# A change to a kernel

A Trainium2 kernel in raw Bass. Each change is traced through the code before it is run; then its result is given, and at the end why.

## The inputs

From the reference program:

~~~python
kernel_name = 'mk_conv_preact_d2_conv_nhwc384_e450c2'
_drawn_inputs = setup_inputs
def setup_inputs(seed: int = 0):
    np.random.seed(seed)
    _w = jnp.asarray
    def _rec_inputs():
        import jax
        import jax.numpy as jnp
        _gk = jax.random.key(seed)
        x = 0.0001064 + 1 * jax.random.normal(jax.random.fold_in(_gk, 1), (2, 256, 256, 384), jnp.float32)
        return x
    x = _rec_inputs()
    def _L0_conv_setup():
        import jax, jax.numpy as jnp
        import numpy as np
        WINDOW = (1, 5, 20)
        FILL = 1.0
        def box_sum(x, axis, w):
            if w == 1:
                return x
            lo = w // 2
            hi = w - lo - 1
            xm = jnp.moveaxis(x, axis, -1)
            shp = xm.shape
            xr = xm.reshape(-1, 1, shp[-1])
            k = jnp.ones((1, 1, w), x.dtype)
            y = jax.lax.conv_general_dilated(xr, k, window_strides=(1,), padding=[(lo, hi)])
            return jnp.moveaxis(y.reshape(shp), -1, axis)
        key = jax.random.key(seed)
        x = jax.random.normal(key, (2, 256, 256, 384), dtype=jnp.float32)
        return {'x': x}
    _L0_conv_all = _L0_conv_setup()
    _L0_conv_in = {k: v for k, v in _L0_conv_all.items() if k in ()}
    del _L0_conv_all
    def _L1_conv_setup():
        import jax, jax.numpy as jnp
        import numpy as np
        WINDOW = (1, 5, 20)
        FILL = 1.0
        def box_sum(x, axis, w):
            if w == 1:
                return x
            lo = w // 2
            hi = w - lo - 1
            xm = jnp.moveaxis(x, axis, -1)
            shp = xm.shape
            xr = xm.reshape(-1, 1, shp[-1])
            k = jnp.ones((1, 1, w), x.dtype)
            y = jax.lax.conv_general_dilated(xr, k, window_strides=(1,), padding=[(lo, hi)])
            return jnp.moveaxis(y.reshape(shp), -1, axis)
        key = jax.random.key(seed)
        x = jax.random.normal(key, (2, 256, 256, 384), dtype=jnp.float32)
        return {'x': x}
    _L1_conv_all = _L1_conv_setup()
    _L1_conv_in = {k: v for k, v in _L1_conv_all.items() if k in ()}
    del _L1_conv_all
    return {
        "x": x,
    }
def setup_inputs(seed=0):
    import zlib
    import numpy as np
    out = dict(_drawn_inputs(seed))
    spreads = {}
    factors = {}
    for name, (base, spread) in spreads.items():
        noise = np.random.default_rng([zlib.crc32(name.encode()), seed]).standard_normal(out[name].shape)
        drawn = base * np.exp(spread * noise) if base else spread * noise
        out[name] = jnp.asarray(drawn.astype(out[name].dtype))
    for name, factor in factors.items():
        out[name] = (out[name] * factor).astype(out[name].dtype)
    return out
~~~

## The kernel

This version passes the check below. Parts that the changes do not touch are left out, as marked.

~~~python
from contextlib import ExitStack
import concourse.bass as bass
from concourse import mybir
from concourse.alu_op_type import AluOpType as ALU
F32 = mybir.dt.float32
ACT = mybir.ActivationFunctionType
P = 128
GROUPS = 32
EPS = 1e-5
W_BOX = 5
C_BOX = 20
C_LO = C_BOX // 2
C_HI = C_BOX - C_LO - 1
TILE_ROWS = 8
PAIRS = TILE_ROWS // 2
BODY = 2 * PAIRS
TINY = 2.0 ** -100
LN_SCALE = 2.0 ** 38
VAR_SCALE = 2.0 ** -40
LN2 = 0.6931471805599453
LN_TABLES = "natural_log_exp_and_others"
def similarity_layers_kernel(nc, x, out):
    B, H, W, C = x.shape
    HALVES = W // P
    KB = C // P
    CG = C // GROUPS
    SEGS = TILE_ROWS * HALVES
    PSEG = 2 * HALVES
    UNITS = 2 * KB
    TILES = H // TILE_ROWS
    NPAIR = H // 2
    LAYERS = 2
    PHASES = [(layer, b) for layer in range(LAYERS) for b in range(B)]
    NP_ = len(PHASES)
    assert W == 2 * P and C == 3 * P and TILES % 4 == 0 and B == 2 and TILES >= 8
    SPLIT = TILES // 2
    CUT = GROUPS // 2
    MID = SPLIT // 2
    UPFRONT = 2
    BESIDE = TILES - UPFRONT
    BESIDE_SPLIT = (SPLIT - UPFRONT) // 2
    BESIDE_END = BESIDE // 2
    REACH = W_BOX // 2
    WN = P + REACH
    HALF_COL = [0, P - REACH]
    c_span = [(max(0, P * k - C_HI), min(C, P * (k + 1) + C_LO)) for k in range(KB)]
    def tiles_of(t, b):
        return t[b].rearrange("h (j p) c -> p (h j) c", p=P)
    x1 = nc.dram_tensor("first_layer_out", x.shape, F32, kind="Internal").ap()
    source = [x, x1]
    target = [x1, out]
    with ExitStack() as ctx:
        def sb(name, shape, dt=F32):
            return ctx.enter_context(nc.sbuf_tensor(name, shape, dt))
        def sem(name):
            return ctx.enter_context(nc.semaphore(name))
# ... lines 57 to 59 left out
        y_out = [y_both[:, i * SEGS:(i + 1) * SEGS, :] for i in range(2)]
        stat_tiles = [x_in[0], x_in[1], y_out[0], y_out[1]]
        stat_pairs = [x_both, y_both]
        centred = [sb(f"centred{i}", [P, PSEG, C]) for i in range(2)]
        square = [sb(f"square{i}", [P, PSEG, C]) for i in range(2)]
        sT = [sb(f"sT{i}", [P, KB, 2 * W]) for i in range(2)]
        tT = [sb(f"tT{i}", [P, KB, 2 * W]) for i in range(2)]
        recip = [sb(f"recip{i}", [P, PSEG, C]) for i in range(2)]
        newton = sb("newton", [P, PSEG, C])
        beside = sb("beside", [P, SEGS, C])
        out_stats = sb("out_stats", [P, GROUPS, SPLIT * 6])
        beside_stats = sb("beside_stats", [P, GROUPS, SPLIT * 6])
        lane_mv = [sb(f"lane_mv{b}", [P, 2, GROUPS, 2]) for b in range(B)]
        stat_tmp = sb("stat_tmp", [P, 5, GROUPS])
# ... lines 74 to 76 left out
        rstd_col = [sb(f"rstd_col{i}", [P, KB]) for i in range(NP_)]
# ... lines 78 to 82 left out
        over_p = sb("over_p", [P, P])
        bias_ln = sb("bias_ln", [P, 1])
        bias_exp = sb("bias_exp", [P, 1])
        bias_var = sb("bias_var", [P, 1])
        bias_rstd = sb("bias_rstd", [P, 1])
        width_ps = [ctx.enter_context(nc.psum_tensor(f"width_ps{i}", [P, 2 * W], F32)) for i in range(3)]
        den_ps = [ctx.enter_context(nc.psum_tensor(f"den_ps{i}", [P, 512], F32)) for i in range(3)]
        num_ps = [ctx.enter_context(nc.psum_tensor(f"num_ps{i}", [P, 512], F32)) for i in range(2)]
        in_landed = [sem(f"in_landed{i}") for i in range(4)]
        out_landed = [sem(f"out_landed{i}") for i in range(2)]
        ones_set = sem("ones_set")
# ... lines 94 to 100 left out
        rows_centred = sem("rows_centred")
        rows_squared = sem("rows_squared")
        width_done = sem("width_done")
        width_taken = sem("width_taken")
        den_done = sem("den_done")
        num_done = sem("num_done")
        log_done = sem("log_done")
        recip_done = sem("recip_done")
        den_used = sem("den_used")
        num_used = sem("num_used")
        ratio_done = sem("ratio_done")
        rows_out = sem("rows_out")
        stats_done = sem("stats_done")
        dve_chain = sem("dve_chain")
        means_asked = sem("means_asked")
        means_given = sem("means_given")
        log_asked = sem("log_asked")
        log_given = sem("log_given")
        mean_ready = sem("mean_ready")
        params_ready = sem("params_ready")
        def pairs_before(ph):
            return ph * NPAIR
        def in_phase(ph, p):
            return (ph + 1, p - NPAIR) if isinstance(p, int) and p >= NPAIR else (ph, p)
        def is_opening(ph, p, n):
            return ph == 0 and isinstance(p, int) and p < n
        def looped(eng, n, body, peeled, cuts=()):
            calls = {at: call for at, call in cuts}
            starts = sorted({0, n} | set(calls) | {p for p in peeled} | {p + 1 for p in peeled if p + 1 < n})
            for lo, hi in zip(starts, starts[1:]):
                if calls.get(lo) is not None:
                    calls[lo]()
                if lo in peeled:
                    body(lo, lo)
                elif hi > lo:
                    with eng.Fori(lo, hi) as i:
                        body(i, lo)
        def finish_pair(ph):
            return BESIDE_END * BODY if ph == 0 else BODY
        chunk = GROUPS // PAIRS
        with nc.Block() as block:
# ... lines 142 to 206 left out
            def loads_before(ph):
                return TILES // 4 + ph * (TILES // 2)
            @block.gpsimd
            def _(pool):
# ... lines 211 to 236 left out
                def centre(ph, p, i, e):
# ... lines 238 to 242 left out
                    if not (ph == 0 and isinstance(p, int) and p < 2):
                        pool.wait_ge(width_done, (ph * NPAIR + p - 1) * UNITS)
                    nc.gpsimd.tensor_tensor(centred[e % 2][:], x_in[slot][:, g * PSEG:(g + 1) * PSEG, :],
                                            mean_row[ph % 2][:].unsqueeze(1).to_broadcast([P, PSEG, C]),
                                            ALU.subtract).then_inc(rows_centred, 1)
                def add_ratio(ph, p, i, e):
                    slot, g = e // PAIRS, e % PAIRS
                    pool.wait_ge(ratio_done, ph * NPAIR + p + 1)
                    nc.gpsimd.tensor_tensor(y_out[slot][:, g * PSEG:(g + 1) * PSEG, :],
                                            x_in[slot][:, g * PSEG:(g + 1) * PSEG, :],
                                            y_out[slot][:, g * PSEG:(g + 1) * PSEG, :],
                                            ALU.subtract).then_inc(rows_out, 1)
                centre(0, 0, 0, 0)
                pool.wait_ge(params_ready, 1)
                centre(0, 1, 0, 1)
                for ph in range(NP_):
# ... lines 259 to 276 left out
            def _(act):
                act.preload_act_table_set(LN_TABLES)
                act.wait_ge(constants_ready, 1)
                def finish_logs(ph):
                    n = ph + 1
                    act.wait_ge(log_asked, n)
                    nc.scalar.activation(stat_tmp[:, 3, :], stat_tmp[:, 2, :], ACT.Ln, bias=bias_var[:],
                                         scale=VAR_SCALE).then_inc(log_given, 1)
                    act.wait_ge(log_given, 2 * n - 1)
                    nc.scalar.activation(stat_tmp[:, 4, :], stat_tmp[:, 3, :], ACT.Exp, bias=bias_rstd[:],
                                         scale=-0.5).then_inc(log_given, 1)
                def squares(ph, p, par, half):
                    if half == 0:
                        act.wait_ge(rows_centred, ph * NPAIR + p + 1)
                        if not is_opening(ph, p, 2):
                            act.wait_ge(width_done, (ph * NPAIR + p - 1) * UNITS)
                    h = slice(half * 2, half * 2 + 2)
                    nc.scalar.activation(square[par][:, h, :], centred[par][:, h, :], ACT.Square
                                         ).then_inc(rows_squared, 1)
                def take(ph, p, par, k, is_t):
                    u = 2 * k + is_t
                    if u == 0:
                        if isinstance(p, int) and p == 0:
                            act.wait_ge(params_ready, ph + 1)
                        if not is_opening(ph, p, 2):
                            act.wait_ge(num_done, (ph * NPAIR + p - 1) * PSEG)
                    act.wait_ge(width_done, (ph * NPAIR + p) * UNITS + u + 1)
                    src = width_ps[u % 3][:]
                    if is_t:
                        nc.scalar.activation(tT[par][:, k, :], src, ACT.Copy, scale=rvar_col[ph][:, k:k + 1]
                                             ).then_inc(width_taken, 1)
                    else:
                        nc.scalar.activation(sT[par][:, k, :], src, ACT.Square, scale=rstd_col[ph][:, k:k + 1]
                                             ).then_inc(width_taken, 1)
                def invert(ph, p, par, i):
                    base = ph * NPAIR
                    if i == 0 and not is_opening(ph, p, 2):
                        act.wait_ge(ratio_done, base + p - 1)
                    act.wait_ge(den_done, (base + p) * PSEG + i + 1)
                    nc.scalar.activation(recip[par][:, i, :], den_ps[i % 3][:, 0:C], ACT.Ln, bias=bias_ln[:],
                                         scale=LN_SCALE).then_inc(log_done, 1)
                    act.wait_ge(log_done, (base + p) * PSEG + i + 1)
                    nc.scalar.activation(recip[par][:, i, :], recip[par][:, i, :], ACT.Exp, bias=bias_exp[:],
                                         scale=-1.0).then_inc(recip_done, 1)
                def step(ph, p, par):
                    (ph1, p1), (ph2, p2) = in_phase(ph, p + 1), in_phase(ph, p + 2)
                    for what in ("S0", "L0", "T0", "L1", "S1", "Q0", "T1", "L2", "Q1", "S2", "T2", "L3"):
                        n = int(what[1])
                        if what[0] == "L":
                            invert(ph, p, par, n)
                        elif what[0] == "Q":
                            if ph2 < NP_:
                                squares(ph2, p2, par, n)
                        elif ph1 < NP_:
                            take(ph1, p1, 1 - par, n, int(what[0] == "T"))
                finish_logs(0)
                for half in range(2):
                    squares(0, 0, 0, half)
                for k in range(KB):
                    take(0, 0, 0, k, 0)
                    take(0, 0, 0, k, 1)
                    if k < 2:
                        squares(0, 1, 1, k)
                for ph in range(NP_):
                    def pairs(i, lo):
                        step(ph, i * 2, 0)
                        step(ph, i * 2 + 1, 1)
                    looped(act, NPAIR // 2, pairs, [0, NPAIR // 2 - 1],
                           [(finish_pair(ph) // 2, lambda: finish_logs(ph + 1))] if ph + 1 < NP_ else [])
            @block.tensor
            def _(pe):
                pe.wait_ge(bands_ready, 1)
                pe.wait_ge(constants_ready, 1)
                def finish_part(ph, part):
                    pe.wait_ge(means_asked, 3 * ph + part)
                    if part < 3:
                        for half in range(2):
                            last = nc.tensor.matmul(num_ps[part - 1][:, 0:GROUPS], over_p[:],
                                                    stat_two[:, 2 * (part - 1), half, :],
                                                    start=(half == 0), stop=(half == 1))
                    else:
                        for k in range(KB):
                            last = nc.tensor.transpose(den_ps[2][:, P * k:P * (k + 1)],
                                                       rstd_row[:, P * k:P * (k + 1)], identity[:])
                    last.then_inc(means_given, 1)
                def width_unit(ph, p, par, k, is_t):
                    u = 2 * k + is_t
                    if u == 0:
                        pe.wait_ge(rows_centred, ph * NPAIR + p + 1)
                    if u == 1:
                        pe.wait_ge(rows_squared, (ph * NPAIR + p + 1) * 2)
                    if not (is_opening(ph, p, 1) and u < 3):
                        pe.wait_ge(width_taken, (ph * NPAIR + p) * UNITS + u - 2)
                    data = square[par] if is_t else centred[par]
                    band = band_wc if is_t else band_w
                    bank = width_ps[u % 3]
                    for r in range(2):
                        for j in range(HALVES):
                            at = r * W + HALF_COL[j]
                            last = nc.tensor.matmul(bank[:, at:at + WN], data[:, r * 2 + j, P * k:P * (k + 1)],
                                                    band[:, j, :], start=(r == 0 and j == 0),
                                                    stop=(r == 1 and j == 1), skip_group_check=True)
                    last.then_inc(width_done, 1)
                def channel_unit(ph, p, par, i, is_num):
                    seg = (ph * NPAIR + p) * PSEG + i
                    if i == 0 and not is_num:
                        pe.wait_ge(width_taken, (ph * NPAIR + p + 1) * UNITS)
                    if is_num:
                        bank, data = num_ps[i % 2], sT[par]
                        if not (is_opening(ph, p, 1) and i < 2):
                            pe.wait_ge(num_used, seg - 1)
                    else:
                        bank, data = den_ps[i % 3], tT[par]
                        if not (is_opening(ph, p, 1) and i < 3):
                            pe.wait_ge(den_used, seg if i == 0 else seg - 2 if i == 3 else seg - 3)
                    at = (i // 2) * W + (i % 2) * P
                    for k in range(KB):
                        lo, hi = c_span[k]
                        last = nc.tensor.matmul(bank[:, lo:hi], data[:, k, at:at + P], band_c[k][:],
                                                start=(k == 0), stop=(k == KB - 1), skip_group_check=True)
                    last.then_inc(num_done if is_num else den_done, 1)
                def step(ph, p, par):
                    ph1, p1 = in_phase(ph, p + 1)
                    finishing = ph + 1 < NP_ and isinstance(p, int) and p == finish_pair(ph)
                    for what in ("S0", "F1", "D0", "F2", "T0", "D1", "S1", "F3", "N0", "T1", "D2", "S2", "N1", "T2",
                                 "D3", "N2", "N3"):
                        n = int(what[1])
                        if what[0] == "F":
                            if finishing:
                                finish_part(ph + 1, n)
                        elif what[0] in "DN":
                            if what == "D2" and finishing:
                                pe.wait_ge(params_ready, ph + 2)
                            channel_unit(ph, p, par, n, what[0] == "N")
                        elif ph1 < NP_:
                            width_unit(ph1, p1, 1 - par, n, int(what[0] == "T"))
                for part in (1, 2):
                    finish_part(0, part)
                for k in range(KB):
                    width_unit(0, 0, 0, k, 0)
                    if k == 0:
                        finish_part(0, 3)
                    width_unit(0, 0, 0, k, 1)
                pe.wait_ge(params_ready, 1)
                for ph in range(NP_):
                    def pairs(i, lo):
                        step(ph, i * 2, 0)
                        step(ph, i * 2 + 1, 1)
# ... lines 425 to 427 left out
            def _(dve):
                links = [0]
                def link(instruction):
                    links[0] += 1
                    instruction.then_inc(dve_chain, 1)
                    dve.wait_ge(dve_chain, links[0])
# ... lines 434 to 444 left out
                def measure(tile, groups, stats, column):
                    for g in groups:
                        last = nc.vector.bn_stats(stats[:, g, bass.ds(column * 6, 6)],
                                                  tile[:, :, CG * g:CG * (g + 1)])
                    return last
                def lane_totals(b, half, groups, stats):
                    for g in groups:
                        last = nc.vector.bn_aggr(lane_mv[b][:, half, g, :], stats[:, g, :])
                    link(last)
# ... lines 454 to 477 left out
                for d in range(REACH):
                    for j, col in ((0, d), (1, WN - 1 - d)):
                        last = nc.vector.tensor_scalar(band_wc[:, j, col:col + 1], band_w[:, j, col:col + 1],
                                                       float(REACH + 1 + d), None, ALU.mult)
                last.then_inc(bands_ready, 1)
                def ask_means(ph):
                    nc.vector.tensor_copy(stat_two[:, 0, :, :], lane_mv[PHASES[ph][1]][:, :, :, 0]
                                          ).then_inc(means_asked, 1)
                def finish(ph):
                    b = PHASES[ph][1]
                    asked, logs = 3 * ph, ph + 1
                    mean_l, var_l = lane_mv[b][:, :, :, 0], lane_mv[b][:, :, :, 1]
                    dve.wait_ge(means_given, asked + 1)
                    mean = num_ps[0][:, 0:GROUPS]
                    link(nc.vector.tensor_tensor(stat_two[:, 1, :, :], mean_l,
                                                 mean.unsqueeze(1).to_broadcast([P, 2, GROUPS]), ALU.subtract))
                    link(nc.vector.tensor_tensor(stat_two[:, 1, :, :], stat_two[:, 1, :, :], stat_two[:, 1, :, :],
                                                 ALU.mult))
                    nc.vector.tensor_tensor(stat_two[:, 2, :, :], stat_two[:, 1, :, :], var_l, ALU.add
                                            ).then_inc(means_asked, 1)
                    nc.vector.tensor_copy(mean_row[ph % 2][:].rearrange("p (g c) -> p g c", c=CG),
                                          mean.unsqueeze(2).to_broadcast([P, GROUPS, CG])
                                          ).then_inc(mean_ready, 1)
                    dve.wait_ge(means_given, asked + 2)
                    nc.vector.tensor_copy(stat_tmp[:, 2, :], num_ps[1][:, 0:GROUPS]).then_inc(log_asked, 1)
                    dve.wait_ge(log_asked, logs)
                    link(nc.vector.tensor_scalar(stat_tmp[:, 0, :], stat_tmp[:, 2, :], EPS, None, ALU.add))
                    dve.wait_ge(log_given, 2 * logs)
                    link(nc.vector.tensor_tensor(stat_tmp[:, 1, :], stat_tmp[:, 4, :], stat_tmp[:, 4, :], ALU.mult))
                    link(nc.vector.tensor_tensor(stat_tmp[:, 1, :], stat_tmp[:, 1, :], stat_tmp[:, 0, :], ALU.mult))
                    link(nc.vector.tensor_scalar(stat_tmp[:, 1, :], stat_tmp[:, 1, :], -0.5, 1.5, ALU.mult, ALU.add))
                    link(nc.vector.tensor_tensor(stat_tmp[:, 1, :], stat_tmp[:, 1, :], stat_tmp[:, 4, :], ALU.mult))
                    nc.vector.tensor_copy(rstd_row[:].rearrange("p (g c) -> p g c", c=CG),
                                          stat_tmp[:, 1, :].unsqueeze(2).to_broadcast([P, GROUPS, CG])
                                          ).then_inc(means_asked, 1)
                    dve.wait_ge(means_given, asked + 3)
                    link(nc.vector.tensor_copy(rstd_col[ph][:], den_ps[2][:, 0:C].rearrange(
                        "p (k n) -> p k n", n=P)[:, :, 0]))
                    nc.vector.tensor_tensor(rvar_col[ph][:], rstd_col[ph][:], rstd_col[ph][:], ALU.mult
                                            ).then_inc(params_ready, 1)
                    dve.wait_ge(params_ready, ph + 1)
                def approach(ph, p, par, i):
                    dve.wait_ge(recip_done, (ph * NPAIR + p) * PSEG + i + 1)
                    if i == 0 and not is_opening(ph, p, 1):
                        dve.wait_ge(ratio_done, ph * NPAIR + p)
                    nc.vector.scalar_tensor_tensor(newton[:, i, :], den_ps[i % 3][:, 0:C], TINY,
                                                   recip[par][:, i, :], ALU.add, ALU.mult).then_inc(den_used, 1)
                def weigh(ph, p, par, i):
                    dve.wait_ge(num_done, (ph * NPAIR + p) * PSEG + i + 1)
                    nc.vector.scalar_tensor_tensor(recip[par][:, i, :], num_ps[i % 2][:, 0:C], TINY,
                                                   recip[par][:, i, :], ALU.add, ALU.mult).then_inc(num_used, 1)
                def divide(ph, i, p, e):
                    slot, g = e // PAIRS, e % PAIRS
                    dve.wait_ge(num_used, (ph * NPAIR + p + 1) * PSEG)
                    dve.wait_ge(den_used, (ph * NPAIR + p + 1) * PSEG)
                    if g == 0 and not is_opening(ph, p, BODY):
                        dve.wait_ge(out_landed[slot], (ph * (TILES // 2) + i) * 16)
                    nc.vector.scalar_tensor_tensor(y_out[slot][:, g * PSEG:(g + 1) * PSEG, :], newton[:], 2.0,
                                                   recip[e % 2][:], ALU.subtract, ALU.mult).then_inc(ratio_done, 1)
                def measure_output(ph, i, lo, e):
                    q, early = e % PAIRS, e < PAIRS
                    quarter = range(q * chunk, (q + 1) * chunk)
                    layer, b = PHASES[ph]
                    if ph == 0 and lo == 0 and early:
                        if q == 0:
                            return
                        if q == 1:
                            dve.wait_ge(in_landed[3], (TILES // 4 + 1) * 16)
                        last = measure(y_out[1], range((q - 1) * chunk, GROUPS if q == 3 else q * chunk),
                                       beside_stats, 1)
                        if q == 3:
                            link(last)
                        return
                    if lo == 0 and early:
                        if ph > B:
                            return
                        tile, column, ends = ph * TILES - 1, TILES - SPLIT - 1, (PHASES[ph - 1][1], 1)
                    elif layer > 0:
                        return
                    else:
                        m = i * 2 + (-1 if early else 0)
                        tile = ph * TILES + m
                        column = m - SPLIT if lo > MID or (lo == MID and not early) else m
                        ends = (b, 0) if lo == MID and early else None
                    if q == 0:
                        dve.wait_ge(rows_out, (tile + 1) * PAIRS)
                    measure(y_out[1 if early else 0], quarter, out_stats, column).then_inc(stats_done, 1)
                    if ends:
                        dve.wait_ge(stats_done, tile * PAIRS + q + 1)
                        lane_totals(*ends, quarter, out_stats)
                def measure_beside(ph, i, lo, e, part):
                    q = e % PAIRS
                    if ph > 0 or lo >= BESIDE_END:
                        return
                    n = i * 2 + e // PAIRS
                    third = [range(GROUPS * t // 3, GROUPS * (t + 1) // 3) for t in range(3)]
                    if part == 0:
                        if lo == BESIDE_SPLIT and e < PAIRS and q < 3:
                            if q == 0:
                                dve.wait_ge(beside_done, n * 3)
                            lane_totals(1, 0, third[q], beside_stats)
                        if lo == BESIDE_END - 1 and e >= PAIRS and q > 0:
                            dve.wait_ge(beside_done, n * 3 + q)
                            lane_totals(1, 1, third[q - 1], beside_stats)
                    if q == 3:
                        return
                    if q == 0 and part == 0:
                        dve.wait_ge(beside_landed, (n + 1) * 16)
                    column = n + UPFRONT - (SPLIT if lo >= BESIDE_SPLIT else 0)
                    last = measure(beside, third[q][3 * part:3 * part + 3] if part < 2 else third[q][6:],
                                   beside_stats, column)
                    if part == 2:
                        last.then_inc(beside_done, 1)
# ... lines 591 to 593 left out
                measure(y_out[0], range(GROUPS), beside_stats, 0).then_inc(tile_measured, 1)
                dve.wait_ge(tile_measured, TILES // 2)
                for ph in range(NP_):
                    def tiles(i, lo):
                        for e in range(BODY):
                            p, par = i * BODY + e, e % 2
                            approach(ph, p, par, 0)
                            approach(ph, p, par, 1)
                            weigh(ph, p, par, 0)
                            measure_beside(ph, i, lo, e, 0)
                            approach(ph, p, par, 2)
                            weigh(ph, p, par, 1)
                            measure_beside(ph, i, lo, e, 1)
                            approach(ph, p, par, 3)
                            weigh(ph, p, par, 2)
                            measure_beside(ph, i, lo, e, 2)
                            finishing = (ph + 1 < NP_ and e == BODY - 1 and lo == finish_pair(ph) // BODY - 1)
                            if finishing:
                                ask_means(ph + 1)
                            weigh(ph, p, par, 3)
                            if finishing:
                                finish(ph + 1)
                            divide(ph, i, p, e)
                            measure_output(ph, i, lo, e)
                    peeled = [0] + [MID] * (PHASES[ph][0] == 0) + [BESIDE_SPLIT, BESIDE_END - 1] * (ph == 0)
                    looped(dve, NPAIR // BODY, tiles, peeled)
def kernel(x):
    import numpy as np
    import concourse.bacc as bacc
    from concourse.bass_utils import run_bass_kernel_spmd
    nc = bacc.Bacc("TRN2", target_bir_lowering=False, num_devices=1, dynamic_dma_scratch_size=1024)
    a = np.ascontiguousarray(x)
    xin = nc.dram_tensor("in_x_dram", a.shape, mybir.dt.from_np(a.dtype), kind="ExternalInput").ap()
    out = nc.dram_tensor("out_0_dram", a.shape, mybir.dt.from_np(a.dtype), kind="ExternalOutput").ap()
    similarity_layers_kernel(nc, xin, out)
    r = run_bass_kernel_spmd(nc, [{"in_x_dram": a}], core_ids=[0])
    return r.results[0]["out_0_dram"]
~~~

## The check

Each version is built for the chip and then run in the instruction-level simulator with its race detector on. The run must end, and the outputs must be finite and agree with the reference within bounds. A version can fail by a data race, a semaphore race, a deadlock, NaN or inf, wrong values, a read of memory that it has not written, or a refusal by the build. The simulator fills memory that was never written with NaN and refuses most reads of bytes that still belong to an earlier tile.

## Change 1, to the kernel above

~~~diff
--- before.py
+++ after.py
@@ -65,7 +65,6 @@
         sT = [sb(f"sT{i}", [P, KB, 2 * W]) for i in range(2)]
         tT = [sb(f"tT{i}", [P, KB, 2 * W]) for i in range(2)]
         recip = [sb(f"recip{i}", [P, PSEG, C]) for i in range(2)]
-        newton = sb("newton", [P, PSEG, C])
         beside = sb("beside", [P, SEGS, C])
         out_stats = sb("out_stats", [P, GROUPS, SPLIT * 6])
         beside_stats = sb("beside_stats", [P, GROUPS, SPLIT * 6])
@@ -85,9 +84,12 @@
         bias_exp = sb("bias_exp", [P, 1])
         bias_var = sb("bias_var", [P, 1])
         bias_rstd = sb("bias_rstd", [P, 1])
-        width_ps = [ctx.enter_context(nc.psum_tensor(f"width_ps{i}", [P, 2 * W], F32)) for i in range(3)]
-        den_ps = [ctx.enter_context(nc.psum_tensor(f"den_ps{i}", [P, 512], F32)) for i in range(3)]
-        num_ps = [ctx.enter_context(nc.psum_tensor(f"num_ps{i}", [P, 512], F32)) for i in range(2)]
+        width_ps = [ctx.enter_context(nc.psum_tensor(f"width_ps{i}", [P, 2 * W], F32)) for i in range(2)]
+        den_ps = [ctx.enter_context(nc.psum_tensor(f"den_ps{i}", [P, 2, 512], F32)) for i in range(2)]
+        num_ps = ctx.enter_context(nc.psum_tensor("num_ps", [P, 2, 512], F32))
+        mean_ps = den_ps[1][:, 0, 0:GROUPS]
+        var_ps = den_ps[1][:, 1, C:C + GROUPS]
+        root_ps = den_ps[1][:, 1, 0:C]
         in_landed = [sem(f"in_landed{i}") for i in range(4)]
         out_landed = [sem(f"out_landed{i}") for i in range(2)]
         ones_set = sem("ones_set")
@@ -108,7 +110,7 @@
         recip_done = sem("recip_done")
         den_used = sem("den_used")
         num_used = sem("num_used")
-        ratio_done = sem("ratio_done")
+        near_done = sem("near_done")
         rows_out = sem("rows_out")
         stats_done = sem("stats_done")
         dve_chain = sem("dve_chain")
@@ -247,7 +249,7 @@
                                             ALU.subtract).then_inc(rows_centred, 1)
                 def add_ratio(ph, p, i, e):
                     slot, g = e // PAIRS, e % PAIRS
-                    pool.wait_ge(ratio_done, ph * NPAIR + p + 1)
+                    pool.wait_ge(num_used, (ph * NPAIR + p + 1) * 2)
                     nc.gpsimd.tensor_tensor(y_out[slot][:, g * PSEG:(g + 1) * PSEG, :],
                                             x_in[slot][:, g * PSEG:(g + 1) * PSEG, :],
                                             y_out[slot][:, g * PSEG:(g + 1) * PSEG, :],
@@ -285,64 +287,64 @@
                     act.wait_ge(log_given, 2 * n - 1)
                     nc.scalar.activation(stat_tmp[:, 4, :], stat_tmp[:, 3, :], ACT.Exp, bias=bias_rstd[:],
                                          scale=-0.5).then_inc(log_given, 1)
-                def squares(ph, p, par, half):
-                    if half == 0:
-                        act.wait_ge(rows_centred, ph * NPAIR + p + 1)
-                        if not is_opening(ph, p, 2):
-                            act.wait_ge(width_done, (ph * NPAIR + p - 1) * UNITS)
-                    h = slice(half * 2, half * 2 + 2)
-                    nc.scalar.activation(square[par][:, h, :], centred[par][:, h, :], ACT.Square
-                                         ).then_inc(rows_squared, 1)
+                def squares(ph, p, par):
+                    act.wait_ge(rows_centred, ph * NPAIR + p + 1)
+                    if not is_opening(ph, p, 2):
+                        act.wait_ge(width_done, (ph * NPAIR + p - 2) * UNITS + KB)
+                    nc.scalar.activation(square[par][:], centred[par][:], ACT.Square).then_inc(rows_squared, 1)
                 def take(ph, p, par, k, is_t):
-                    u = 2 * k + is_t
-                    if u == 0:
-                        if isinstance(p, int) and p == 0:
-                            act.wait_ge(params_ready, ph + 1)
-                        if not is_opening(ph, p, 2):
-                            act.wait_ge(num_done, (ph * NPAIR + p - 1) * PSEG)
+                    u = k if is_t else KB + k
+                    if is_t and k == 0 and isinstance(p, int) and p == 0:
+                        act.wait_ge(params_ready, ph + 1)
+                    if k == 0 and not is_opening(ph, p, 2):
+                        act.wait_ge(den_done if is_t else num_done, (ph * NPAIR + p - 1) * 2)
                     act.wait_ge(width_done, (ph * NPAIR + p) * UNITS + u + 1)
-                    src = width_ps[u % 3][:]
+                    src = width_ps[u % 2][:]
                     if is_t:
                         nc.scalar.activation(tT[par][:, k, :], src, ACT.Copy, scale=rvar_col[ph][:, k:k + 1]
                                              ).then_inc(width_taken, 1)
                     else:
                         nc.scalar.activation(sT[par][:, k, :], src, ACT.Square, scale=rstd_col[ph][:, k:k + 1]
                                              ).then_inc(width_taken, 1)
-                def invert(ph, p, par, i):
-                    base = ph * NPAIR
-                    if i == 0 and not is_opening(ph, p, 2):
-                        act.wait_ge(ratio_done, base + p - 1)
-                    act.wait_ge(den_done, (base + p) * PSEG + i + 1)
-                    nc.scalar.activation(recip[par][:, i, :], den_ps[i % 3][:, 0:C], ACT.Ln, bias=bias_ln[:],
+                def invert(ph, p, par, h):
+                    halves = (ph * NPAIR + p) * 2 + h + 1
+                    if not is_opening(ph, p, 2):
+                        act.wait_ge(num_used, (ph * NPAIR + p - 2) * 2 + h + 1)
+                    act.wait_ge(den_done, halves)
+                    both = recip[par][:, 2 * h:2 * h + 2, :]
+                    nc.scalar.activation(both, den_ps[h][:, :, 0:C], ACT.Ln, bias=bias_ln[:],
                                          scale=LN_SCALE).then_inc(log_done, 1)
-                    act.wait_ge(log_done, (base + p) * PSEG + i + 1)
-                    nc.scalar.activation(recip[par][:, i, :], recip[par][:, i, :], ACT.Exp, bias=bias_exp[:],
-                                         scale=-1.0).then_inc(recip_done, 1)
+                    act.wait_ge(log_done, halves)
+                    nc.scalar.activation(both, both, ACT.Exp, bias=bias_exp[:], scale=-1.0).then_inc(recip_done, 1)
                 def step(ph, p, par):
                     (ph1, p1), (ph2, p2) = in_phase(ph, p + 1), in_phase(ph, p + 2)
-                    for what in ("S0", "L0", "T0", "L1", "S1", "Q0", "T1", "L2", "Q1", "S2", "T2", "L3"):
+                    finishing = ph + 1 < NP_ and isinstance(p, int) and p == finish_pair(ph)
+                    for what in ("T0", "L0", "G0", "T1", "T2", "Q0", "S0", "L1", "S1", "S2"):
                         n = int(what[1])
                         if what[0] == "L":
                             invert(ph, p, par, n)
+                        elif what[0] == "G":
+                            if finishing:
+                                finish_logs(ph + 1)
                         elif what[0] == "Q":
                             if ph2 < NP_:
-                                squares(ph2, p2, par, n)
+                                squares(ph2, p2, par)
                         elif ph1 < NP_:
                             take(ph1, p1, 1 - par, n, int(what[0] == "T"))
                 finish_logs(0)
-                for half in range(2):
-                    squares(0, 0, 0, half)
+                squares(0, 0, 0)
                 for k in range(KB):
-                    take(0, 0, 0, k, 0)
                     take(0, 0, 0, k, 1)
-                    if k < 2:
-                        squares(0, 1, 1, k)
+                take(0, 0, 0, 0, 0)
+                squares(0, 1, 1)
+                take(0, 0, 0, 1, 0)
+                take(0, 0, 0, 2, 0)
                 for ph in range(NP_):
                     def pairs(i, lo):
                         step(ph, i * 2, 0)
                         step(ph, i * 2 + 1, 1)
-                    looped(act, NPAIR // 2, pairs, [0, NPAIR // 2 - 1],
-                           [(finish_pair(ph) // 2, lambda: finish_logs(ph + 1))] if ph + 1 < NP_ else [])
+                    looped(act, NPAIR // 2, pairs,
+                           [0, NPAIR // 2 - 1] + ([finish_pair(ph) // 2] if ph + 1 < NP_ else []))
             @block.tensor
             def _(pe):
                 pe.wait_ge(bands_ready, 1)
@@ -351,25 +353,25 @@
                     pe.wait_ge(means_asked, 3 * ph + part)
                     if part < 3:
                         for half in range(2):
-                            last = nc.tensor.matmul(num_ps[part - 1][:, 0:GROUPS], over_p[:],
+                            last = nc.tensor.matmul((mean_ps, var_ps)[part - 1], over_p[:],
                                                     stat_two[:, 2 * (part - 1), half, :],
                                                     start=(half == 0), stop=(half == 1))
                     else:
                         for k in range(KB):
-                            last = nc.tensor.transpose(den_ps[2][:, P * k:P * (k + 1)],
+                            last = nc.tensor.transpose(root_ps[:, P * k:P * (k + 1)],
                                                        rstd_row[:, P * k:P * (k + 1)], identity[:])
                     last.then_inc(means_given, 1)
                 def width_unit(ph, p, par, k, is_t):
-                    u = 2 * k + is_t
-                    if u == 0:
-                        pe.wait_ge(rows_centred, ph * NPAIR + p + 1)
-                    if u == 1:
-                        pe.wait_ge(rows_squared, (ph * NPAIR + p + 1) * 2)
-                    if not (is_opening(ph, p, 1) and u < 3):
-                        pe.wait_ge(width_taken, (ph * NPAIR + p) * UNITS + u - 2)
+                    u, pair = (k if is_t else KB + k), ph * NPAIR + p
+                    if k == 0 and is_t:
+                        pe.wait_ge(rows_squared, pair + 1)
+                    if k == 0 and not is_t:
+                        pe.wait_ge(rows_centred, pair + 1)
+                    if not (is_opening(ph, p, 1) and u < 2):
+                        pe.wait_ge(width_taken, pair * UNITS + u - 1)
                     data = square[par] if is_t else centred[par]
                     band = band_wc if is_t else band_w
-                    bank = width_ps[u % 3]
+                    bank = width_ps[u % 2]
                     for r in range(2):
                         for j in range(HALVES):
                             at = r * W + HALF_COL[j]
@@ -378,28 +380,29 @@
                                                     stop=(r == 1 and j == 1), skip_group_check=True)
                     last.then_inc(width_done, 1)
                 def channel_unit(ph, p, par, i, is_num):
-                    seg = (ph * NPAIR + p) * PSEG + i
-                    if i == 0 and not is_num:
-                        pe.wait_ge(width_taken, (ph * NPAIR + p + 1) * UNITS)
+                    pair, h = ph * NPAIR + p, i // 2
+                    if i == 0:
+                        pe.wait_ge(width_taken, pair * UNITS + (UNITS if is_num else KB))
                     if is_num:
-                        bank, data = num_ps[i % 2], sT[par]
-                        if not (is_opening(ph, p, 1) and i < 2):
-                            pe.wait_ge(num_used, seg - 1)
+                        bank, data = num_ps[:, i % 2, :], sT[par]
+                        if i % 2 == 0 and not (is_opening(ph, p, 1) and h == 0):
+                            pe.wait_ge(num_used, pair * 2 + h)
                     else:
-                        bank, data = den_ps[i % 3], tT[par]
-                        if not (is_opening(ph, p, 1) and i < 3):
-                            pe.wait_ge(den_used, seg if i == 0 else seg - 2 if i == 3 else seg - 3)
+                        bank, data = den_ps[h][:, i % 2, :], tT[par]
+                        if i % 2 == 0 and not is_opening(ph, p, 1):
+                            pe.wait_ge(den_used, pair * 2 + h - 1)
                     at = (i // 2) * W + (i % 2) * P
                     for k in range(KB):
                         lo, hi = c_span[k]
                         last = nc.tensor.matmul(bank[:, lo:hi], data[:, k, at:at + P], band_c[k][:],
                                                 start=(k == 0), stop=(k == KB - 1), skip_group_check=True)
-                    last.then_inc(num_done if is_num else den_done, 1)
+                    if i % 2 == 1:
+                        last.then_inc(num_done if is_num else den_done, 1)
                 def step(ph, p, par):
                     ph1, p1 = in_phase(ph, p + 1)
                     finishing = ph + 1 < NP_ and isinstance(p, int) and p == finish_pair(ph)
-                    for what in ("S0", "F1", "D0", "F2", "T0", "D1", "S1", "F3", "N0", "T1", "D2", "S2", "N1", "T2",
-                                 "D3", "N2", "N3"):
+                    for what in ("F1", "D0", "T0", "D1", "F2", "T1", "N0", "F3", "T2", "N1", "D2", "S0", "D3", "S1",
+                                 "N2", "S2", "N3"):
                         n = int(what[1])
                         if what[0] == "F":
                             if finishing:
@@ -412,11 +415,10 @@
                             width_unit(ph1, p1, 1 - par, n, int(what[0] == "T"))
                 for part in (1, 2):
                     finish_part(0, part)
-                for k in range(KB):
-                    width_unit(0, 0, 0, k, 0)
-                    if k == 0:
-                        finish_part(0, 3)
-                    width_unit(0, 0, 0, k, 1)
+                width_unit(0, 0, 0, 0, 1)
+                finish_part(0, 3)
+                for u in range(1, UNITS):
+                    width_unit(0, 0, 0, u % KB, int(u < KB))
                 pe.wait_ge(params_ready, 1)
                 for ph in range(NP_):
                     def pairs(i, lo):
@@ -481,6 +483,8 @@
                                                        float(REACH + 1 + d), None, ALU.mult)
                 last.then_inc(bands_ready, 1)
                 def ask_means(ph):
+                    if ph > 0:
+                        dve.wait_ge(den_used, (pairs_before(ph - 1) + finish_pair(ph - 1)) * 2)
                     nc.vector.tensor_copy(stat_two[:, 0, :, :], lane_mv[PHASES[ph][1]][:, :, :, 0]
                                           ).then_inc(means_asked, 1)
                 def finish(ph):
@@ -488,7 +492,7 @@
                     asked, logs = 3 * ph, ph + 1
                     mean_l, var_l = lane_mv[b][:, :, :, 0], lane_mv[b][:, :, :, 1]
                     dve.wait_ge(means_given, asked + 1)
-                    mean = num_ps[0][:, 0:GROUPS]
+                    mean = mean_ps
                     link(nc.vector.tensor_tensor(stat_two[:, 1, :, :], mean_l,
                                                  mean.unsqueeze(1).to_broadcast([P, 2, GROUPS]), ALU.subtract))
                     link(nc.vector.tensor_tensor(stat_two[:, 1, :, :], stat_two[:, 1, :, :], stat_two[:, 1, :, :],
@@ -499,7 +503,7 @@
                                           mean.unsqueeze(2).to_broadcast([P, GROUPS, CG])
                                           ).then_inc(mean_ready, 1)
                     dve.wait_ge(means_given, asked + 2)
-                    nc.vector.tensor_copy(stat_tmp[:, 2, :], num_ps[1][:, 0:GROUPS]).then_inc(log_asked, 1)
+                    nc.vector.tensor_copy(stat_tmp[:, 2, :], var_ps).then_inc(log_asked, 1)
                     dve.wait_ge(log_asked, logs)
                     link(nc.vector.tensor_scalar(stat_tmp[:, 0, :], stat_tmp[:, 2, :], EPS, None, ALU.add))
                     dve.wait_ge(log_given, 2 * logs)
@@ -511,35 +515,37 @@
                                           stat_tmp[:, 1, :].unsqueeze(2).to_broadcast([P, GROUPS, CG])
                                           ).then_inc(means_asked, 1)
                     dve.wait_ge(means_given, asked + 3)
-                    link(nc.vector.tensor_copy(rstd_col[ph][:], den_ps[2][:, 0:C].rearrange(
+                    link(nc.vector.tensor_copy(rstd_col[ph][:], root_ps.rearrange(
                         "p (k n) -> p k n", n=P)[:, :, 0]))
                     nc.vector.tensor_tensor(rvar_col[ph][:], rstd_col[ph][:], rstd_col[ph][:], ALU.mult
                                             ).then_inc(params_ready, 1)
                     dve.wait_ge(params_ready, ph + 1)
-                def approach(ph, p, par, i):
-                    dve.wait_ge(recip_done, (ph * NPAIR + p) * PSEG + i + 1)
-                    if i == 0 and not is_opening(ph, p, 1):
-                        dve.wait_ge(ratio_done, ph * NPAIR + p)
-                    nc.vector.scalar_tensor_tensor(newton[:, i, :], den_ps[i % 3][:, 0:C], TINY,
-                                                   recip[par][:, i, :], ALU.add, ALU.mult).then_inc(den_used, 1)
-                def weigh(ph, p, par, i):
-                    dve.wait_ge(num_done, (ph * NPAIR + p) * PSEG + i + 1)
-                    nc.vector.scalar_tensor_tensor(recip[par][:, i, :], num_ps[i % 2][:, 0:C], TINY,
-                                                   recip[par][:, i, :], ALU.add, ALU.mult).then_inc(num_used, 1)
-                def divide(ph, i, p, e):
-                    slot, g = e // PAIRS, e % PAIRS
-                    dve.wait_ge(num_used, (ph * NPAIR + p + 1) * PSEG)
-                    dve.wait_ge(den_used, (ph * NPAIR + p + 1) * PSEG)
-                    if g == 0 and not is_opening(ph, p, BODY):
+                def approach(ph, p, par, h):
+                    dve.wait_ge(recip_done, (ph * NPAIR + p) * 2 + h + 1)
+                    near = den_ps[h][:, :, 0:C]
+                    nc.vector.scalar_tensor_tensor(near, near, TINY, recip[par][:, 2 * h:2 * h + 2, :],
+                                                   ALU.add, ALU.mult).then_inc(near_done, 1)
+                def correct(ph, p, par, h):
+                    dve.wait_ge(near_done, (ph * NPAIR + p) * 2 + h + 1)
+                    both = recip[par][:, 2 * h:2 * h + 2, :]
+                    nc.vector.scalar_tensor_tensor(both, den_ps[h][:, :, 0:C], 2.0, both, ALU.subtract, ALU.mult
+                                                   ).then_inc(den_used, 1)
+                def weigh(ph, p, i, e, h):
+                    slot, at = e // PAIRS, (e % PAIRS) * PSEG + 2 * h
+                    dve.wait_ge(num_done, (ph * NPAIR + p) * 2 + h + 1)
+                    dve.wait_ge(den_used, (ph * NPAIR + p) * 2 + h + 1)
+                    if h == 0 and e % PAIRS == 0 and not is_opening(ph, p, BODY):
                         dve.wait_ge(out_landed[slot], (ph * (TILES // 2) + i) * 16)
-                    nc.vector.scalar_tensor_tensor(y_out[slot][:, g * PSEG:(g + 1) * PSEG, :], newton[:], 2.0,
-                                                   recip[e % 2][:], ALU.subtract, ALU.mult).then_inc(ratio_done, 1)
-                def measure_output(ph, i, lo, e):
+                    nc.vector.scalar_tensor_tensor(y_out[slot][:, at:at + 2, :], num_ps[:, :, 0:C], TINY,
+                                                   recip[e % 2][:, 2 * h:2 * h + 2, :], ALU.add, ALU.mult
+                                                   ).then_inc(num_used, 1)
+                def measure_output(ph, i, lo, e, part):
                     q, early = e % PAIRS, e < PAIRS
                     quarter = range(q * chunk, (q + 1) * chunk)
+                    eighth = quarter[part * chunk // 2:(part + 1) * chunk // 2]
                     layer, b = PHASES[ph]
                     if ph == 0 and lo == 0 and early:
-                        if q == 0:
+                        if q == 0 or part == 0:
                             return
                         if q == 1:
                             dve.wait_ge(in_landed[3], (TILES // 4 + 1) * 16)
@@ -559,9 +565,12 @@
                         tile = ph * TILES + m
                         column = m - SPLIT if lo > MID or (lo == MID and not early) else m
                         ends = (b, 0) if lo == MID and early else None
-                    if q == 0:
+                    if q == 0 and part == 0:
                         dve.wait_ge(rows_out, (tile + 1) * PAIRS)
-                    measure(y_out[1 if early else 0], quarter, out_stats, column).then_inc(stats_done, 1)
+                    last = measure(y_out[1 if early else 0], eighth, out_stats, column)
+                    if part == 0:
+                        return
+                    last.then_inc(stats_done, 1)
                     if ends:
                         dve.wait_ge(stats_done, tile * PAIRS + q + 1)
                         lane_totals(*ends, quarter, out_stats)
@@ -597,24 +606,22 @@
                     def tiles(i, lo):
                         for e in range(BODY):
                             p, par = i * BODY + e, e % 2
+                            finishing = (ph + 1 < NP_ and e == BODY - 1 and lo == finish_pair(ph) // BODY - 1)
+                            measure_beside(ph, i, lo, e, 0)
                             approach(ph, p, par, 0)
+                            measure_beside(ph, i, lo, e, 1)
+                            correct(ph, p, par, 0)
+                            weigh(ph, p, i, e, 0)
+                            measure_beside(ph, i, lo, e, 2)
+                            measure_output(ph, i, lo, e, 0)
                             approach(ph, p, par, 1)
-                            weigh(ph, p, par, 0)
-                            measure_beside(ph, i, lo, e, 0)
-                            approach(ph, p, par, 2)
-                            weigh(ph, p, par, 1)
-                            measure_beside(ph, i, lo, e, 1)
-                            approach(ph, p, par, 3)
-                            weigh(ph, p, par, 2)
-                            measure_beside(ph, i, lo, e, 2)
-                            finishing = (ph + 1 < NP_ and e == BODY - 1 and lo == finish_pair(ph) // BODY - 1)
+                            correct(ph, p, par, 1)
                             if finishing:
                                 ask_means(ph + 1)
-                            weigh(ph, p, par, 3)
+                            weigh(ph, p, i, e, 1)
                             if finishing:
                                 finish(ph + 1)
-                            divide(ph, i, p, e)
-                            measure_output(ph, i, lo, e)
+                            measure_output(ph, i, lo, e, 1)
                     peeled = [0] + [MID] * (PHASES[ph][0] == 0) + [BESIDE_SPLIT, BESIDE_END - 1] * (ph == 0)
                     looped(dve, NPAIR // BODY, tiles, peeled)
 def kernel(x):
~~~

### Trace

1. The hunks in order.
 - `newton` goes, which frees SBUF.
 - `width_ps` goes from three banks to two. `den_ps` becomes two tensors `[P, 2, 512]`, `num_ps` one. `mean_ps`, `var_ps` and `root_ps` now lie in `den_ps[1]`.
 - `ratio_done` becomes `near_done`.
 - Pool `add_ratio` waits on `num_used`.
 - ACT: `squares` covers a whole pair, `take` has the T units first, `invert` covers two segments, and `finish_logs` moves into the step as "G0".
 - PE: `finish_part` targets, unit numbers, bank choice, half counts and step order.
 - DVE: `ask_means` gains a wait, `finish` reads the new places, `approach`/`correct`/`weigh` replace `approach`/`weigh`/`divide`, `measure_output` is split, and the order of `tiles` changes.

2. PSUM space and operands. 2 + 4 + 2 = 8 banks of 2 KiB, exactly the 16 KiB of a partition. One matmul writes `bank[:, lo:hi]` with `bank = den_ps[h][:, i % 2, :]`, so it stays inside one bank. ACT `Ln` reads `den_ps[h][:, :, 0:C]` across two banks; the Trainium skill allows one instruction to read several. `approach` has one PSUM tensor input, one SBUF input and an fp32 PSUM output. `correct` and `weigh` also have one PSUM input each. All are legal.

3. Arithmetic. r is about 1/den; near = (den + TINY)·r; `correct` gives (near − 2)·r, about −1/den; `weigh` gives −num/den; `add_ratio` computes x − y_out. The old `divide` gave (newton − 2)·(num·r), the same product regrouped. The sign is kept.

4. Width banks. PE waits `width_taken >= pair * UNITS + u - 1`. For pair 1, u=0 this is 5, so units 0 to 4 of pair 0 are taken; the bank u%2=0 was last used by unit 4. For u=5 it is pair·6+4, so unit 3, the previous user of bank 1, is out. The take order T0 T1 T2 S0 S1 S2 on ACT matches the PE order, with u = k or KB + k on both sides.

5. Reuse of SBUF operands. `squares` of pair q waits `width_done >= (q-2)*6+3`: the T units of q−2, which read `square[par]`, are done. `take` waits for `den_done` or `num_done` at (q−1)·2, all halves of q−2, before `tT` or `sT` is overwritten. D0 needs `pair*6+3`, N0 `pair*6+6`. Pool's printed `width_done` wait in `centre` still covers PE's last read of `centred`, and the T units of that pair come after ACT's square.

6. Denominator banks. D0 waits `den_used >= pair*2-1`, which is `correct(pair-1, 0)`; D2 waits pair·2, `correct(pair-1, 1)`. Can ACT still read the bank? `Ln` precedes `Exp` by `log_done`, then `recip_done` gates `approach`, `near_done` gates `correct`. Every reader is therefore behind `den_used`. `den_done` is incremented only at odd i; the Trainium skill says matmuls complete in order, so both segments are covered. The in-place PSUM write leaves the written-bits alone, but the next channel unit opens with `start=(k == 0)` and clears its bank.

7. Numerators. N0 waits `num_used >= pair*2`, N2 pair·2+1; pair 0 skips only h=0. DVE reads both banks in `weigh` only after `num_done` for the half. `weigh` also waits `den_used`, its own `correct`, so the DVE read-after-write on `recip` has a semaphore. ACT rewrites half h of `recip[par]` only after `num_used >= (p-2)*2+h+1`, the weigh that read it. Pool waits (p+1)·2, both halves. Closed.

8. Statistics inside `den_ps[1]`: can they meet live data? With TILES=32, finish_pair is 120, then 8. DVE at pair 119 runs `correct(…,1)`, then `ask_means(1)` waits `den_used >= 240`, which is 120 pairs times two, before incrementing `means_asked`. PE's F1 in step 120 thus writes a bank whose ACT and DVE readers have finished. For phase 2 the count is (128+8)·2 = 272, matching pair 8 ahead in phase 1. D0 and D1 touch only `den_ps[0]`. F2 writes `var_ps` in the second bank while DVE may copy `mean` from the first: different banks. F3 shares its bank with `var_ps`, but `means_asked` 3 comes after `log_asked` was awaited. D2 waits `params_ready, ph + 2`, incremented after the linked read of `root_ps`.

9. Does this finishing cycle close on itself? DVE's `finish` starts after `weigh(119, 1)`. PE needs for T0 only takes of pair 120 and squares of 121, both ACT step 119. F2 needs DVE's second request, which needs only F1. N0 needs `num_used` 240, already made. ACT's G0 comes after T0 and L0; L0 needs D1, before F2. F3 follows the logs, and D2 follows DVE. T2 needs the take of T0 of pair 121, before G0. Nobody waits backwards.

10. The opening. PE issues both means parts, then T0, which waits `rows_squared` 1. ACT reaches that after `finish_logs(0)`, which needs part 2 but not part 3. Then F3, `params_ready`, and ACT takes three T units and S0 before `squares(0, 1, 1)`. Pool centres pair 1 after `params_ready` 1. Unit 5 needs `width_taken` 4, the S0 take. No cycle.

11. Steady-state liveness. ACT's Q0 in step p asks for `centre(p+2)`, whose `width_done` wait of (p+1)·6 is met by PE step p−1. Pool's surrounding loop is left out. In the old order Q0 and Q1 also stood before L3, on which `ratio_done` for p depended, so that loop cannot place `add_ratio(p)` ahead of `centre(p+2)`. PE S1 needs the take of T2, S2 the take of S0, both ahead of ACT's wait on later units. L1 needs D3, which needs nothing of the same pair's second half.

12. `y_out` and statistics. `weigh` h=0 at g=0 waits `out_landed[slot]` before the first write, as `divide` did. `measure_output` part 0 at e=0 waits `rows_out` 8i, pairs up to p−1, whose weighs are already issued. At e=4 it needs pair p−1 too. `eighth` is range slices of four groups; both halves cover the quarter, and `stats_done` rises once, so its counts hold. In phase 0, lo=0, early, only part 1 measures the loaded tile, before e=4 writes `y_out[1]`.

13. `measure_beside` part 0 now stands first in the pair. The wait on `beside_landed` at q=0 needs a load freed by `beside_done` from q=2 of the earlier tile. The load's own code is left out. At lo=14, e=7 the last `lane_totals` precedes `ask_means`.

14. Leftover names: no printed line still uses `newton`, `ratio_done` or `divide`. Whether the omitted lines do cannot be seen.

15. Weighing. No printed line gives a fault. The riskiest new access is F1 writing `mean_ps` into a bank of `den_ps[1]`; `dve.wait_ge(den_used, (pairs_before(ph - 1) + finish_pair(ph - 1)) * 2)` closes it, with D2's `params_ready` wait on the far side. The forecast is a pass, with the unseen Pool and DMA loops as the remaining doubt.

Verdict before the run: it passes the check (chance of passing: 86 in 100).

### Result

The version passed the check. It also gave the right result on a Trainium2 chip.

## Why change 1 passed

A near version failed with a data race:

~~~text
PsumBankConflict: PSUM bank conflict (core 0): PE WRITE(den_ps1) and the earlier DVE READ(den_ps1) both use PSUM bank 4, partitions 0-31, and nothing orders them: the earlier instruction is DVE instruction #3371 and engine PE is only synchronized with DVE instructions through #3370.
[cut]
~~~

From that version to this one:

~~~diff
--- before.py
+++ after.py
@@ -484,4 +484,6 @@
                 last.then_inc(bands_ready, 1)
                 def ask_means(ph):
+                    if ph > 0:
+                        dve.wait_ge(den_used, (pairs_before(ph - 1) + finish_pair(ph - 1)) * 2)
                     nc.vector.tensor_copy(stat_two[:, 0, :, :], lane_mv[PHASES[ph][1]][:, :, :, 0]
                                           ).then_inc(means_asked, 1)
@@ -614,7 +616,7 @@
                             measure_output(ph, i, lo, e, 0)
                             approach(ph, p, par, 1)
+                            correct(ph, p, par, 1)
                             if finishing:
                                 ask_means(ph + 1)
-                            correct(ph, p, par, 1)
                             weigh(ph, p, i, e, 1)
                             if finishing:
~~~

The place most likely to break is `mean_ps`, now `den_ps[1][:, 0, 0:GROUPS]`: the statistics matmul F1 writes a bank that DVE still uses for the previous pair's second half. The code's rule is that PE starts F1 on `means_asked` alone, so that increment must follow the last DVE read of `den_ps[1]`.

This version issues `correct(ph, p, par, 1)` before `ask_means(ph + 1)`. It also waits `den_used` for `(pairs_before(ph - 1) + finish_pair(ph - 1)) * 2`: 120 · 2 = 240 for the first hand-over and (128 + 8) · 2 = 272 for the second. Every correction before the finishing pair has then completed, and ACT's earlier `Ln` read is covered through `log_done` and `recip_done`.

The near version had no such wait and issued the correction directly after `ask_means`. Its message fits: PE is synchronized through #3370, likely the `stat_two` copy that raises `means_asked`, while #3371, likely the `correct` that follows, reads `den_ps1` in bank 4. With two width banks and two for `den_ps[0]`, bank 4 is the one holding `mean_ps`. The PSUM page makes such a TensorE write against a VectorE read an error on the chip; the near version there is not run. Whether the move or the wait alone would pass is not run.

The trace in hindsight. Step 8 decided it: it recounted 240 and 272 and placed `correct` ahead of the request that releases F1. Steps 6 and 7 close the other reuse of `den_ps` and `num_ps` with correct counts. Step 11's remark on where Pool places `add_ratio`, step 13's on what frees the `beside` buffer, and step 14's on unused names rest on left-out lines. The pass settles those doubts for the simulator run, and the right result on a Trainium2 chip agrees.

To carry over. When a change moves a side result into a PSUM bank that a main pipeline also uses, check that the semaphore releasing the TensorE write is raised only after the pipeline's last read of that bank has completed, and count that wait with real numbers.
